# A change to a kernel

A Trainium2 kernel in raw Bass. Each change is traced through the code before it is run; then its result is given, and at the end why.

## The inputs

From the reference program:

~~~python
kernel_name = 'mk_gnn_resnorm_d2_gnn_r8_466ef2'
~~~

The reference program's inputs, by name, type and shape:

~~~text
x: float32 [6250, 512]
src: int32 [106250]
dst: int32 [106250]
L0_gnn_W_l: float32 [512, 512]
L0_gnn_b_l: float32 [512]
L0_gnn_W_r: float32 [512, 512]
L1_gnn_W_self: float32 [512, 512]
L1_gnn_b_self: float32 [512]
L1_gnn_W_neigh: float32 [512, 512]
L1_gnn_b_neigh: float32 [512]
L1_gnn_ln_gamma: float32 [512]
L1_gnn_ln_beta: float32 [512]
~~~

## The kernel

This version passes the check below. Parts that the changes do not touch are left out, as marked.

~~~python
import concourse.bass as bass
from concourse import mybir
from contextlib import ExitStack
P = 128
def gnn_two_layers(nc, x, src, dst, w_l_t, b_l, w_r_t, w_self_t, b_self, w_neigh_t, b_neigh, gamma, beta, out):
    f32, f16, bf16, i32 = mybir.dt.float32, mybir.dt.float16, mybir.dt.bfloat16, mybir.dt.int32
    ALU, ACT, AX = mybir.AluOpType, mybir.ActivationFunctionType, mybir.AxisListType
    ds = bass.ds
    N, D = x.shape
    E = src.shape[0]
    T = -(-N // P)
    LAST = N - (T - 1) * P
    KC = D // P
    U = 16
    H = U // 2
    EC = -(-(-(-E // P)) // U) * U
    EFULL, EREST = E // EC, E - E // EC * EC
    GROUP = (2, 1)
    GROUPS = [-(-(-(-E // (P * g)) + T - 1) * g // U) * U // g for g in GROUP]
    assert all((E + T * (P * g - 1)) // (P * g) <= n for n, g in zip(GROUPS, GROUP))
    CHUNKS = [n * g for n, g in zip(GROUPS, GROUP)]
    WIN = P * GROUP[0]
    NWIN = -(-E // WIN)
    WB = 4
    WP = NWIN // WB
    WREST = E - (NWIN - 1) * WIN
    assert WB * WP == NWIN and GROUPS[0] <= 512 and NWIN + T - 1 <= GROUPS[0]
    CW = max(CHUNKS)
    EPS = 1e-5
    GB = 8
    SB = 8
    PB = 4
    TW = 2 * D + 4
    XS = 14
    HS = 10
    assert D ** 0.5 * 2 ** HS < 65504
    BATCH = 7
    NOWHERE = 8191
# ... lines 39 to 41 left out
    with ctx:
        def sb(name, shape, dt):
            return ctx.enter_context(nc.sbuf_tensor(name, shape, dt))
        def sem(name):
            return ctx.enter_context(nc.semaphore(name))
# ... lines 47 to 55 left out
        flat = sb("flat", [P, 6 * EC], f32)
# ... lines 57 to 85 left out
        MB = PB
        RB = 3
        HC = EC // 2
        MARK = 2.0 ** 18
# ... lines 90 to 107 left out
        HB = 4
        PAIR = [0, 1, 2] * 5 + [1]
        assert len(PAIR) == U
        def pair_before(k):
            return next(d for d in range(1, U + 1) if PAIR[(k - d) % U] == PAIR[k])
        acc = sb("acc", [P, T, D + 1], f32)
        rdeg = sb("rdeg", [P, T], f32)
        has = sb("has", [P, T], f32)
# ... lines 116 to 121 left out
        PICK = 2 * KC * D // P
        vec = [where[:, :, :].bitcast(f32).rearrange("p a c -> p (a c)")[:, k * D:(k + 1) * D] for k in range(3)]
        vec += [edges[:, :, :].bitcast(f32).rearrange("p a c -> p (a c)")[:, k * D:(k + 1) * D] for k in range(2)]
        OB = 4
        plain = rows[:, :, :].rearrange("p b w -> p (b w)")
        own = plain[:, 0:2 * OB * D].bitcast(f32).rearrange("p (b d) -> p b d", b=OB)
# ... lines 128 to 130 left out
        mean_nb = flat[:, 0:2 * D].rearrange("p (b d) -> p b d", b=2)
        t_nb = flat[:, 2 * D:4 * D].rearrange("p (b d) -> p b d", b=2)
        t_own = flat[:, 4 * D:6 * D].rearrange("p (b d) -> p b d", b=2)
        r, y = flat[:, 6 * D:7 * D], flat[:, 7 * D:8 * D]
        hin, uout, h_t = (flat[:, k * D:(k + 1) * D] for k in (8, 7, 0))
        part_t = flat[:, 0:2 * D].rearrange("p (b d) -> p b d", b=2)
        rr = [flat[:, 2 * D:3 * D], spot[:, :, :].rearrange("p a c -> p (a c)").bitcast(f32)]
        yy = [flat[:, 3 * D:4 * D], flat[:, 4 * D:5 * D], apart[:, :, :].rearrange("p a c -> p (a c)").bitcast(f32),
              onehot[:, :, :].rearrange("p a c -> p (a c)").bitcast(f32)]
        hb = flat[:, 5 * D:7 * D].rearrange("p (b d) -> p b d", b=2)
        assert 9 * D <= 6 * EC
        u_in = [a[:, 0:D] if a.dtype == f32 else a[:, 0:D].bitcast(f32) for a in (g_loc[0], g_idx[0], g_loc[1], g_idx[1])]
        sum_a, nm_a, sq_a, sd_a, rs_a = (sb(f"{n}_a", [P, OB], f32) for n in ("sum", "nm", "sq", "sd", "rs"))
        sum_b, nm_b, sq_b, sd_b, rs_b, nb_b = (sb(f"{n}_b", [P, OB], f32) for n in ("sum", "nm", "sq", "sd", "rs", "nb"))
        st = sb("st", [P, 6], f32)
        mv = sb("mv", [P, 2], f32)
        sd = sb("sd", [P, 1], f32)
        rs = sb("rs", [P, 1], f32)
        ps = ctx.enter_context(nc.psum_tensor("ps", [P, 8, 512], f32))
        tables = [nc.dram_tensor(f"table{l}", [T * P, TW], f16, kind="Internal").ap() for l in range(2)]
        h_dram = nc.dram_tensor("h_scratch", [T * P, D], f32, kind="Internal").ap()
        u_dram = nc.dram_tensor("u_scratch", [T * P, D], f32, kind="Internal").ap()
        s_pad = sem("s_pad")
        s_edges = sem("s_edges")
        s_wins = sem("s_wins")
        s_vec = sem("s_vec")
        s_x = [sem(f"s_x{k}") for k in range(5)]
        s_iota = sem("s_iota")
        s_sel = sem("s_sel")
        s_const = sem("s_const")
        s_w = sem("s_w")
        v = sem("v")
# ... lines 163 to 188 left out
        s_deg = sem("s_deg")
        s_own = [sem(f"s_own{k}") for k in range(OB)]
# ... lines 191 to 198 left out
        s_res = sem("s_res")
        s_st = [sem(f"s_st{k}") for k in range(2)]
        s_lin = sem("s_lin")
        s_ltr = sem("s_ltr")
        s_ltc = sem("s_ltc")
        s_lproj = sem("s_lproj")
        s_lev = sem("s_lev")
        s_lst = sem("s_lst")
        s_uin = [sem(f"s_uin{k}") for k in range(OB)]
        s_ub = sem("s_ub")
        s_bb = sem("s_bb")
        s_hb = sem("s_hb")
        s_y = sem("s_y")
        s_sum = sem("s_sum")
        s_na = sem("s_na")
        s_nm = sem("s_nm")
        s_sqa = sem("s_sqa")
        s_sqb = sem("s_sqb")
        s_ra = sem("s_ra")
        s_rb = sem("s_rb")
        s_y1 = sem("s_y1")
        s_da = sem("s_da")
        s_db = sem("s_db")
        s_nb = sem("s_nb")
# ... lines 223 to 228 left out
        XG = 12
        def chunk0(layer):
            return layer * CHUNKS[0]
        def group0(layer):
            return layer * GROUPS[0]
        def slot_tiles(slots, k):
            return (T - 1 - k) // slots + 1
        def stored(layer, t, k):
            n = (t - k) // 2 + 1
            return 32 * n if layer == 0 else 32 * slot_tiles(2, k) + 16 * n
        def loaded(layer, t, k):
            return 16 * (layer * slot_tiles(OB, k) + (t - k) // OB + 1)
        def over_tiles(eng, body):
            for t in range(OB):
                body(t, t)
            with eng.Fori(1, T // OB - 1) as i:
                for k in range(OB):
                    body(OB * i + k, k)
            for t in range(T // OB * OB - OB, T):
                body(t, t % OB)
        def mod2(t, k):
            return k % 2
        FULL16 = EFULL // 16 * 16
        @block.sync
        def _(sp):
# ... lines 254 to 276 left out
            for layer in range(2):
# ... lines 278 to 280 left out
                else:
                    sp.wait_ge(lists[1]["placed"], EC)
                    for n, a in enumerate((b_l, b_self, b_neigh, gamma, beta)):
                        sp.dma_start(vec[n], a.rearrange("(o d) -> o d", o=1).to_broadcast([P, D])).then_inc(s_vec, 16)
                sp.dma_start(w_a[:], wa.rearrange("(k p) n -> p k n", p=P)).then_inc(s_w, 16)
                sp.dma_start(w_b[:], wb.rearrange("(k p) n -> p k n", p=P)).then_inc(s_w, 16)
                source = (x, h_dram)[layer]
                target = (h_dram, out)[layer]
                def load(t, k, n=P):
                    sp.dma_start(own[0:n, k, :], source[ds(t * P, n), :] if not isinstance(t, int)
                                 else source[t * P:t * P + n, :]).then_inc(s_own[k], 16)
                    if layer == 1:
                        sp.dma_start(u_in[k], u_dram[ds(t * P, P), :] if not isinstance(t, int)
                                     else u_dram[t * P:t * P + P, :]).then_inc(s_uin[k], 16)
                def tile(t, k):
                    rows_of = (lambda a: a[t * P:t * P + n, :]) if isinstance(t, int) else (lambda a: a[ds(t * P, n), :])
                    if layer == 0:
                        n = P
                        sp.wait_ge(s_res, t + 1)
                        sp.dma_start(rows_of(target), res[:, k % 2, :]).then_inc(s_st[k % 2], 16)
                        sp.dma_start(rows_of(tables[1]), res_tab[:, k % 2, :]).then_inc(s_st[k % 2], 16)
                    else:
                        n = LAST if isinstance(t, int) and t == T - 1 else P
                        if not isinstance(t, int) or t + OB < T:
                            sp.wait_ge(s_y, t + 1)
                            load(t + OB, k)
                        sp.wait_ge(s_out, t + 1)
                        sp.dma_start(rows_of(target), res[0:n, k % 2, :]).then_inc(s_st[k % 2], 16)
                        return
                    if not isinstance(t, int) or t + OB < T:
                        last = isinstance(t, int) and t + OB == T - 1
                        load(t + OB, k, LAST if last else P)
                if layer == 1:
                    for k in range(2):
                        sp.wait_ge(s_st[k], stored(0, T - 1 - (T - 1 - k) % 2, k))
                    def side(t):
                        sp.dma_start(hin, h_dram[t * P:t * P + P, :] if isinstance(t, int)
                                     else h_dram[ds(t * P, P), :]).then_inc(s_lin, 16)
                    def side_store(t):
                        sp.wait_ge(s_lev, t + 1)
                        sp.dma_start(u_dram[t * P:t * P + P, :] if isinstance(t, int)
                                     else u_dram[ds(t * P, P), :], uout).then_inc(s_lst, 16)
                    side(0)
                    with sp.Fori(1, T) as t:
                        sp.wait_ge(s_ltr, t)
                        side(t)
                        side_store(t - 1)
                    side_store(T - 1)
                    sp.wait_ge(s_lst, 16 * T)
                sp.wait_ge(s_mm, chunk0(layer) + CHUNKS[layer])
                for t in range(OB):
                    load(t, t)
                over_tiles(sp, tile)
            for k in range(2):
                sp.wait_ge(s_st[k], stored(1, T - 1 - (T - 1 - k) % 2, k))
        @block.gpsimd
        def _(pool):
            nc.gpsimd.iota(iota_node[:], pattern=[[1, P]], base=0, channel_multiplier=0,
                           allow_small_or_imprecise_dtypes=True).then_inc(s_iota, 1)
            nc.gpsimd.iota(iota_chunk[:], pattern=[[1, CW]], base=0, channel_multiplier=0,
                           allow_small_or_imprecise_dtypes=True).then_inc(s_iota, 1)
            nc.gpsimd.iota(iota_bin[:], pattern=[[1, T]], base=0, channel_multiplier=0,
                           allow_small_or_imprecise_dtypes=True).then_inc(s_iota, 1)
            nc.gpsimd.memset(tri[:], 1.0).then_inc(s_sel, 1)
            nc.gpsimd.memset(ident[:], 0.0).then_inc(s_sel, 1)
            nc.gpsimd.memset(ones[:], 1.0).then_inc(s_const, 1)
            nc.gpsimd.memset(zeros[:], 0.0)
            nc.gpsimd.memset(row_unit[:], 2.0 ** -HS)
            nc.gpsimd.memset(eps[:], EPS).then_inc(s_const, 1)
            pool.wait_ge(s_sel, 2)
            nc.gpsimd.affine_select(out=tri[:], in_=tri[:], compare_op=ALU.is_gt, fill=0.0, base=0,
                                    pattern=[[1, P]], channel_multiplier=-1).then_inc(s_const, 1)
            nc.gpsimd.affine_select(out=ident[:], in_=ident[:], compare_op=ALU.not_equal, fill=1.0, base=0,
                                    pattern=[[1, P]], channel_multiplier=-1).then_inc(s_const, 1)
            pool.wait_ge(s_scale, 1)
            with pool.Fori(0, T // BATCH) as i:
                for k in range(BATCH):
                    pool.wait_ge(s_high, BATCH * i + k + 1)
                    nc.gpsimd.tensor_copy(rows[:, k, 2 * D:2 * D + 2].bitcast(f32), scale[:, ds(BATCH * i + k, 1)])
                    nc.gpsimd.tensor_copy(rows[:, k, 2 * D + 2:2 * D + 4].bitcast(bf16)[:, 0:1],
# ... lines 361 to 363 left out
            for layer in range(2):
                if layer == 0:
                    for k in range(BATCH):
                        pool.wait_ge(s_tab[k], 16 * (T // BATCH))
                else:
                    def clear(t, k):
                        pool.wait_ge(s_mean, t + 1)
                        nc.gpsimd.tensor_copy(acc[:, ds(t, 1), :].rearrange("p o d -> p (o d)"),
                                              zeros[:]).then_inc(s_zero, 1)
                    over_tiles(pool, clear)
                    for k in range(2):
                        pool.wait_ge(s_st[k], stored(0, T - 1 - (T - 1 - k) % 2, k))
                def gathers(i, first=False):
                    for k in range(U):
                        if k % H == 0:
                            pool.wait_ge(s_idx, (layer * CHUNKS[0]) // H + 2 * i + k // H + 1)
                        if not (first and k < GB):
                            used = chunk0(layer) + U * i + k - GB + 1
                            if not isinstance(used, int):
                                used = pool.to_reg(used)
                            pool.wait_ge(s_sel, 2)
                            pool.wait_ge(s_mm, used)
                        nc.gpsimd.indirect_dma_start(
                            out=rows[:, k % GB, :], out_offset=None, in_=tables[layer][:, :],
                            in_offset=bass.IndirectOffsetOnAxis(ap=idx_ring[:, k:k + 1], axis=0),
                        ).then_inc(s_row[k % GB], 16)
                gathers(0, first=(layer == 0))
                with pool.Fori(1, CHUNKS[layer] // U) as i:
                    gathers(i)
            pool.wait_ge(s_deg, 2)
            def biases(t, k):
                if not (isinstance(t, int) and t == 0):
                    pool.wait_ge(s_ub, t)
                nc.gpsimd.tensor_scalar(hin, vec[2], has[:, ds(t, 1)], None, ALU.mult).then_inc(s_bb, 1)
                pool.wait_ge(s_bb, t + 1)
                pool.wait_ge(s_uin[k], 16 * ((t - k) // OB + 1))
                nc.gpsimd.tensor_tensor(u_in[k], u_in[k], hin, ALU.add).then_inc(s_ub, 1)
                pool.wait_ge(s_own[k], loaded(1, t, k))
                if not (isinstance(t, int) and t < 2):
                    pool.wait_ge(s_y, t - 1)
                nc.gpsimd.tensor_tensor(hb[:, k % 2, :], own[:, k, :], vec[4], ALU.add).then_inc(s_hb, 1)
            for t in range(T):
                biases(t, t % OB)
        @block.vector
        def _(dve):
            V = nc.vector
            steps = [0]
            chain = [v]
            def link(ins):
                steps[0] += 1
                ins.then_inc(chain[0], 1)
                dve.wait_ge(chain[0], steps[0])
            def loop(n, per, body, start=0):
                begun = steps[0]
                with dve.Fori(start, n) as i:
                    steps[0] = begun + (i - start) * per
                    body(i)
                steps[0] = begun + (n - start) * per
# ... lines 422 to 430 left out
            dve.wait_ge(s_const, 4)
            V.scalar_tensor_tensor(tri_mark[:], ident[:], MARK, tri[:], ALU.mult, ALU.add).then_inc(s_mark, 1)
            dve.wait_ge(s_edges, 16 * 9)
            link(V.tensor_tensor(pos[:, 0:EC], edges[:, 1, :], dst_next, ALU.is_gt))
            V.tensor_reduce(bad[:], pos[:, 0:EC], AX.X, ALU.add).then_inc(s_flag, 1)
            dve.wait_ge(s_wins, 16 * 2 * (2 * WB + 1))
            dve.wait_ge(s_iota, 3)
# ... lines 438 to 441 left out
            link(V.tensor_scalar(w_tf[:], w_ti[:], float(T - 1), None, ALU.min))
            V.scalar_tensor_tensor(w_n[:], w_tf[:, 1, :], 1.0, w_tf[:, 0, :], ALU.add, ALU.subtract).then_inc(s_wn, 1)
            dve.wait_ge(s_w0, 1)
            link(V.tensor_copy(w_0[:], ps[0:WP, 0, 0:WB]))
            link(V.tensor_tensor(w_1[:], w_0[:], w_n[:], ALU.add))
            link(V.tensor_tensor(w_d[:], w_tf[:, 0, :], w_0[:], ALU.subtract))
            for b in range(WB):
                V.tensor_scalar(win_t[:, b, :], ones[0:WP, :], w_d[:, b:b + 1], None, ALU.mult)
                link(V.tensor_scalar(w_hot[:, b, :], iota_chunk[0:WP, 0:GROUPS[0]], w_0[:, b:b + 1], None, ALU.is_ge))
                V.scalar_tensor_tensor(w_hot[:, b, :], iota_chunk[0:WP, 0:GROUPS[0]], w_1[:, b:b + 1],
                                       w_hot[:, b, :], ALU.is_lt, ALU.mult).then_inc(s_whot, 1)
            dve.wait_ge(s_flag, 2)
            V.tensor_scalar(unsorted[:], ps[0:1, 0, 64:65], 1.0, None, ALU.min).then_inc(s_flag, 1)
            group = "p (c g) -> p c g"
            def maxima(k0, k1):
                for k in range(k0, k1):
                    tiles = slice(k * XG, min((k + 1) * XG, T))
                    dve.wait_ge(s_x[k], 16)
                    link(V.tensor_reduce(top[:, tiles], acc[:, tiles, 0:D], AX.X, ALU.max, apply_absolute_value=True))
# ... lines 461 to 470 left out
            def make_mask(s, n, b):
                if n >= MB:
                    dve.wait_ge(s["used"], n - MB + 1)
                V.tensor_scalar(mask[n % MB], binf[:], iota_bin[:, b:b + 1], None, ALU.is_equal).then_inc(s["mask"], 1)
            def bin_starts(layer):
# ... lines 476 to 505 left out
                link(V.tensor_scalar(part_i, start_i, 127, None, ALU.bitwise_and))
                V.tensor_scalar(start_lo, part_i, 0.5, None, ALU.mult).then_inc(s["starts"], 1)
                dve.wait_ge(s["starts"], 1)
                link(V.memset(pos, MARK - 1.0))
            def positions(layer, beside=None):
                s = lists[layer]
                halves = "p (h c) -> p h c"
# ... lines 513 to 531 left out
            def unpack(layer):
                s, n = lists[layer], CHUNKS[layer]
                dve.wait_ge(s["placed"], EC)
                halves = "p (h c) -> p h c"
                v2i, v2h = (flat[:, k * 1024:k * 1024 + n].bitcast(i32) for k in (0, 1))
                link(V.tensor_copy(v2i.rearrange(halves, h=2), ps[:, 2:4, 0:n // 2]))
                link(V.tensor_scalar(v2h, v2i, 8, None, ALU.arith_shift_right))
                link(V.scalar_tensor_tensor(g_idx[layer][:].rearrange(halves, h=2), ps[:, 0:2, 0:n // 2], 8.0,
                                            v2h.rearrange(halves, h=2), ALU.mult, ALU.add))
                link(V.tensor_scalar(v2h, v2i, 255, None, ALU.bitwise_and))
                link(V.tensor_scalar(g_loc[layer][:], v2h, -1.0, None, ALU.add))
            dve.wait_ge(s_flag, 3)
            flag = dve.value_load(unsorted[0:1, 0:1], min_val=0, max_val=1)
            with dve.If(flag > 0):
                outer, steps[0], chain[0] = steps[0], 0, v_gen
                bin_starts(0)
                positions(0)
                def bin_column(c, k, first=False):
                    s = lists[0]
                    col = PB * c + k
                    if not first:
                        dve.wait_ge(s["placed"], col - PB + 1)
                    V.tensor_scalar(put1[:, k, :], iota_node[:], lo[:, ds(col, 1)], val1[:, ds(col, 1)],
                                    ALU.is_equal, ALU.mult)
                    V.tensor_scalar(put2[:, k, :], iota_node[:], lo[:, ds(col, 1)], val2[:, ds(col, 1)],
                                    ALU.is_equal, ALU.mult)
                    V.tensor_scalar(where[:, k, 0:CHUNKS[0]], iota_chunk[:, 0:CHUNKS[0]], hi[:, ds(col, 1)], None,
                                    ALU.is_equal).then_inc(s["where"], 1)
# ... lines 560 to 573 left out
            def low(t):
                k = t % BATCH
                dve.wait_ge(s_high, t + 1)
                V.scalar_tensor_tensor(rows[:, k, D:2 * D], acc[:, t, 0:D], inv[:, t:t + 1], rows[:, k, 0:D], ALU.mult,
                                       ALU.subtract).then_inc(s_low, 1)
            positions(1, beside=low)
            def hand_over(layer, i, half):
                V.tensor_scalar(loc_ring[:, half * H:half * H + H], g_loc[layer][:, ds(i * U + half * H, H)],
                                -1.0 if layer else 1.0, None, ALU.mult)
                V.tensor_copy(idx_ring[:, half * H:half * H + H],
                              g_idx[layer][:, ds(i * U + half * H, H)]).then_inc(s_idx, 1)
            def hot(layer, i, k, first):
                n = chunk0(layer) + U * i + k
                dve.wait_ge(s_row[k % GB], 16 * (chunk0(layer) // GB + (U // GB) * i + k // GB + 1))
                assert SB == GB
                V.tensor_scalar(onehot[:, k % SB, :], iota_node[:], loc_ring[:, k:k + 1],
                                rows[:, k % GB, 2 * D:2 * D + 2].bitcast(f32), ALU.is_equal, ALU.mult).then_inc(s_hot, 1)
            def add(layer, i, q, first=False):
                g = GROUP[layer]
                done = group0(layer) + U // g * i + q
                tile = dve.value_load(g_tile[layer][0:1, ds(U // g * i + q, 1)], min_val=0, max_val=T - 1)
                if not (first and q == 0):
                    dve.wait_ge(s_acc, done)
                dve.wait_ge(s_mm, chunk0(layer) + U * i + g * (q + 1))
                part = ps[:, 4 + 2 * (q % 2):6 + 2 * (q % 2), :].rearrange("p b c -> p (b c)")[:, 0:D + 1]
                tile_acc = acc[:, ds(tile, 1), :].rearrange("p o d -> p (o d)")
                V.tensor_tensor(tile_acc, tile_acc, part, ALU.add).then_inc(s_acc, 1)
            def spots(i, k, first):
                s, col = lists[1], U * i + k
# ... lines 603 to 613 left out
                                    iota_node[:].rearrange("p (o j) -> p o j", o=1).to_broadcast([P, PB, P]),
                                    lo_ring[:, k:k + PB].rearrange("p (b o) -> p b o", o=1).to_broadcast([P, PB, P]),
                                    ALU.is_equal).then_inc(s["spot"], PB)
                if not (first and k < PB):
                    dve.wait_ge(s["placed"], col - PB + 1)
                V.tensor_scalar(where[:, k % PB, 0:CHUNKS[1]], iota_chunk[:, 0:CHUNKS[1]], hi_ring[:, k:k + 1], None,
                                ALU.is_equal).then_inc(s["where"], 1)
            def evict(t):
                dve.wait_ge(s_lproj, t + 1)
                if not isinstance(t, int):
                    dve.wait_ge(s_lst, 16 * t)
                V.tensor_tensor(uout, ps[:, 1, :], vec[1], ALU.add).then_inc(s_lev, 1)
            def chunks(layer, i, first=False, last=False, place=False):
                g = GROUP[layer]
                for k in range(U):
                    if k % H == 0 and not (first and layer == 0 and k == 0):
                        dve.wait_ge(s_hot, chunk0(layer) + U * i + k)
                    if k == 0:
                        hand_over(layer, i, 1)
                        dve.wait_ge(s_idx, (layer * CHUNKS[0]) // H + 2 * i + 1)
                    if k == H and not last:
                        hand_over(layer, i + 1, 0)
                        dve.wait_ge(s_idx, (layer * CHUNKS[0]) // H + 2 * i + 2)
                    if place:
                        spots(i, k, first)
                    hot(layer, i, k, first and layer == 0)
                    if k % g == 0 and k // g >= 2:
                        add(layer, i, k // g - 2, first and layer == 0)
                    elif k % g == 0 and not first:
                        add(layer, i - 1, U // g - 2 + k // g)
                if last:
                    add(layer, i, U // g - 2)
                    add(layer, i, U // g - 1)
            def add_chunk(i, k):
                n = U * i + k
                tile = dve.value_load(g_tile[1][0:1, ds(n, 1)], min_val=0, max_val=T - 1)
                dve.wait_ge(s_acc, group0(1) + n)
                dve.wait_ge(s_mm, chunk0(1) + n + 1)
                part = ps[:, 2 + 2 * PAIR[k]:4 + 2 * PAIR[k], :].rearrange("p b c -> p (b c)")[:, 0:D + 1]
                tile_acc = acc[:, ds(tile, 1), :].rearrange("p o d -> p (o d)")
                V.tensor_tensor(tile_acc, tile_acc, part, ALU.add).then_inc(s_acc, 1)
            def adds(i, first=False, last=False, side=None):
                if not first:
                    dve.wait_ge(s_mm, chunk0(1) + U * i)
                hand_over(1, i, 1)
                if not first:
                    add_chunk(i - 1, U - 1)
                for k in range(U - 1):
                    if side is not None and k == U // 2 - 2:
                        evict(side)
                    if k == H - 1 and not last:
                        dve.wait_ge(s_mm, chunk0(1) + U * i + H)
                        hand_over(1, i + 1, 0)
                    add_chunk(i, k)
                if last:
                    add_chunk(i, U - 1)
            for layer in range(2):
                iters = CHUNKS[layer] // U
# ... lines 672 to 676 left out
                        chunks(0, i, place=True)
                    with dve.Fori(EC // U, iters - 1) as i:
                        chunks(0, i)
                    chunks(0, iters - 1, last=True)
                    unpack(1)
                else:
                    dve.wait_ge(s_hot, CHUNKS[0])
                    hand_over(1, 0, 0)
                    dve.wait_ge(s_zero, 7 + T)
                    adds(0, first=True)
                    adds(1, side=0)
                    with dve.Fori(2, T + 1) as i:
                        adds(i, side=i - 1)
                    with dve.Fori(T + 1, iters - 1) as i:
                        adds(i)
                    adds(iters - 1, last=True)
                dve.wait_ge(s_acc, group0(layer) + GROUPS[layer])
                link(V.tensor_scalar(rdeg[:], acc[:, :, D], 1.0, None, ALU.max))
                link(V.tensor_scalar(has[:], acc[:, :, D], 1.0, None, ALU.min))
                V.reciprocal(rdeg[:], rdeg[:]).then_inc(s_deg, 1)
                if layer == 0:
                    dve.wait_ge(s_vec, 16 * 5)
# ... lines 699 to 704 left out
                def tile(t, k):
                    steps[0] = begun + t * per
                    part, slot = ps[:, 4 + 2 * (k % 2), :], k % 2
                    dve.wait_ge(s_proj, t + 1)
                    link(V.scalar_tensor_tensor(r, vec[0], has[:, ds(t, 1)], part, ALU.mult, ALU.add))
                    link(V.tensor_tensor(r, r, own[:, k, :], ALU.add))
                    V.bn_stats(st[:], r).then_inc(v, 1)
                    steps[0] += 1
                    now = steps[0] if isinstance(steps[0], int) else dve.to_reg(steps[0])
                    dve.wait_ge(s_edges, 16 * 9)
                    dve.wait_ge(v, now)
                    V.bn_aggr(mv[:], st[:]).then_inc(s_var, 1)
                    dve.wait_ge(s_var, t + 1)
                    dve.wait_ge(s_sd, t + 1)
                    link(V.reciprocal(rs[:], sd[:]))
                    if not (isinstance(t, int) and t < 2):
                        dve.wait_ge(s_st[slot], stored(0, t - 2, slot))
                    link(V.tensor_scalar(res[:, slot, :], r, mv[:, 0:1], rs[:, 0:1], ALU.subtract, ALU.mult))
                    link(V.tensor_scalar(res_tab[:, slot, 0:D], res[:, slot, :], 2.0 ** HS, None, ALU.mult))
                    V.scalar_tensor_tensor(res_tab[:, slot, D:2 * D], res[:, slot, :], 2.0 ** HS,
                                           res_tab[:, slot, 0:D], ALU.mult, ALU.subtract).then_inc(s_res, 1)
                    if isinstance(t, int):
                        assert steps[0] == begun + (t + 1) * per, (steps[0], begun, t)
                over_tiles(dve, tile)
            def since(count, t, n):
                if not (isinstance(t, int) and t < n):
                    dve.wait_ge(count, t - n + 1)
            def relus(t, k):
                x1, col = rr[k % 2], slice(k, k + 1)
                dve.wait_ge(s_pp, t + 1)
                dve.wait_ge(s_ub, t + 1)
                since(s_sqa, t, 2)
                since(s_y1, t, 2)
                V.scalar_tensor_tensor(x1, ps[:, 4 + k, :], rdeg[:, ds(t, 1)], u_in[k], ALU.mult, ALU.add).then_inc(s_ev, 1)
                dve.wait_ge(s_ev, t + 1)
                dve.wait_ge(s_own[k], loaded(1, t, k))
                V.scalar_tensor_tensor(x1, x1, 0.0, own[:, k, :], ALU.max, ALU.add, accum_out=sum_a[:, col]).then_inc(s_sum, 1)
                dve.wait_ge(s_sum, t + 1)
                V.tensor_scalar(nm_a[:, col], sum_a[:, col], -1.0 / D, None, ALU.mult).then_inc(s_na, 1)
            def centre(t, k):
                col = slice(k, k + 1)
                dve.wait_ge(s_na, t + 1)
                since(s_out, t, OB)
                V.scalar_tensor_tensor(yy[k], rr[k % 2], nm_a[:, col], vec[3], ALU.add, ALU.mult).then_inc(s_y1, 1)
                dve.wait_ge(s_da, t + 1)
                V.reciprocal(rs_a[:, col], sd_a[:, col]).then_inc(s_ra, 1)
            def outer_sums(t, k):
                col = slice(k, k + 1)
                dve.wait_ge(s_y1, t + 1)
                dve.wait_ge(s_ra, t + 1)
                dve.wait_ge(s_hb, t + 1)
                V.scalar_tensor_tensor(yy[k], yy[k], rs_a[:, col], hb[:, k % 2, :], ALU.mult, ALU.add,
                                       accum_out=sum_b[:, col]).then_inc(s_y, 1)
                dve.wait_ge(s_y, t + 1)
                V.tensor_scalar(nm_b[:, col], sum_b[:, col], -1.0 / D, None, ALU.mult).then_inc(s_nm, 1)
            def factors(t, k):
                col = slice(k, k + 1)
                dve.wait_ge(s_db, t + 1)
                V.reciprocal(rs_b[:, col], sd_b[:, col]).then_inc(s_rb, 1)
                dve.wait_ge(s_rb, t + 1)
                V.tensor_tensor(nb_b[:, col], nm_b[:, col], rs_b[:, col], ALU.mult).then_inc(s_nb, 1)
            def norms(t, k):
                relus(t, k)
                if not (isinstance(t, int) and t < 2):
                    factors(t - 2, (k + 2) % OB)
                if not (isinstance(t, int) and t < 1):
                    outer_sums(t - 1, (k + 3) % OB)
                centre(t, k)
            over_tiles(dve, norms)
            factors(T - 2, (T - 2) % OB)
            outer_sums(T - 1, (T - 1) % OB)
            factors(T - 1, (T - 1) % OB)
        @block.tensor
        def _(pe):
            def mm(*args, **kw):
                return nc.tensor.matmul(*args, skip_group_check=True, **kw)
            pe.wait_ge(s_const, 4)
            pe.wait_ge(s_flag, 1)
            mm(ps[:, 0, 64:65], ones[:], bad[:], start=True, stop=True).then_inc(s_flag, 1)
            pe.wait_ge(s_wn, 1)
            for b in range(WB):
# ... lines 786 to 795 left out
            def prepare(layer):
# ... lines 797 to 805 left out
                pe.wait_ge(s["cs"], 1)
                mm(ps[0:T, 6, 0:1], tri[0:T, 0:T], nch[:], start=True, stop=True).then_inc(s["cscol"], 1)
                pe.wait_ge(s["past"], 1)
                half = GROUPS[layer] // 2
# ... lines 810 to 828 left out
                pe.wait_ge(s["list"], 1)
            def place(layer, col, k, start=False, stop=False):
                s, half = lists[layer], CHUNKS[layer] // 2
                pe.wait_ge(s["where"], col + 1)
                if layer:
                    pe.wait_ge(s["put"], col + 1)
                for n, put in enumerate((put1, put2)):
                    for b in range(2):
                        last = mm(ps[:, 2 * n + b, 0:half], put[:, k % PB, :],
                                  where[:, k % PB, b * half:(b + 1) * half], start=start, stop=stop)
                last.then_inc(s["placed"], 1)
# ... lines 840 to 851 left out
            def side_turn(t):
                pe.wait_ge(s_lin, 16 * (t + 1))
                if not isinstance(t, int):
                    pe.wait_ge(s_ltc, t)
                for j in range(KC):
                    last = nc.tensor.transpose(ps[:, 0, j * P:(j + 1) * P], hin[:, j * P:(j + 1) * P], ident[:])
                last.then_inc(s_ltr, 1)
            def side_product(t, j):
                if j == 0:
                    pe.wait_ge(s_ltc, t + 1)
                    if not isinstance(t, int):
                        pe.wait_ge(s_lev, t)
                last = mm(ps[:, 1, :], h_t[:, j * P:(j + 1) * P], w_b[:, j, :], start=(j == 0), stop=(j == KC - 1))
                if j == KC - 1:
                    last.then_inc(s_lproj, 1)
            def sums(layer, i, first=False, placing=None):
                g = GROUP[layer]
                for k in range(U):
# ... lines 870 to 882 left out
                    mm(ps[:, bank + 1, 0:1], lhs, row[:, 2 * D + 2:2 * D + 4].bitcast(bf16)[:, 0:1],
                       start=start, stop=stop).then_inc(s_mm, 1)
            def row_sums(i, first=False, side=None):
                for k in range(U):
                    n = U * i + k
# ... lines 888 to 896 left out
                    mm(ps[:, bank + 1, 0:1], lhs, row[:, 2 * D + 2:2 * D + 4].bitcast(bf16)[:, 0:1],
                       start=True, stop=True).then_inc(s_mm, 1)
                    if side is not None and k == 1:
                        side_turn(side)
                    if side is not None and k >= U // 2 and k % 2 == 0:
                        side_product(side, (k - U // 2) // 2)
            for layer in range(2):
# ... lines 904 to 923 left out
                def turn(t, k):
                    g = layer * T + t
                    pe.wait_ge(s_mean, g + 1)
                    if not (isinstance(g, int) and g == 0):
                        pe.wait_ge(s_tc, g)
                    for j in range(KC):
                        nc.tensor.transpose(ps[:, 0, j * P:(j + 1) * P], mean_nb[:, k % 2, j * P:(j + 1) * P], ident[:])
                    pe.wait_ge(s_own[k % OB], loaded(layer, t, k % OB))
                    for j in range(KC):
                        last = nc.tensor.transpose(ps[:, 1, j * P:(j + 1) * P], own[:, k % OB, j * P:(j + 1) * P], ident[:])
                    last.then_inc(s_tr, 1)
                def tile(t, k):
                    g = layer * T + t
                    if not (isinstance(t, int) and t == T - 1):
                        turn(t + 1, k + 1)
                    pe.wait_ge(s_tc, g + 1)
                    if not (isinstance(g, int) and g < 2):
                        pe.wait_ge(s_res, g - 1)
                    for n, (lhs, w) in enumerate(((t_nb, w_a), (t_own, w_b))):
                        for j in range(KC):
                            last = mm(ps[:, 4 + 2 * (k % 2), :], lhs[:, k % 2, j * P:(j + 1) * P], w[:, j, :],
                                      start=(n == 0 and j == 0), stop=(n == 1 and j == KC - 1))
                    last.then_inc(s_proj, 1)
                turn(0, 0)
                over_tiles(pe, tile)
            def turn_sum(t, k):
                if not (isinstance(t, int) and t < 2):
                    pe.wait_ge(s_ptc, t - 1)
                for j in range(KC):
                    last = nc.tensor.transpose(ps[:, k % 2, j * P:(j + 1) * P],
                                               acc[:, t, j * P:(j + 1) * P], ident[:])
                last.then_inc(s_pt, 1)
            def project(t, k):
                if not (isinstance(t, int) and t == T - 1):
                    turn_sum(t + 1, k + 1)
                pe.wait_ge(s_ptc, t + 1)
                if not (isinstance(t, int) and t < OB):
                    pe.wait_ge(s_ev, t - OB + 1)
                for j in range(KC):
                    last = mm(ps[:, 4 + k, :], part_t[:, k % 2, j * P:(j + 1) * P], w_a[:, j, :],
                              start=(j == 0), stop=(j == KC - 1))
                last.then_inc(s_pp, 1)
# ... lines 966 to 987 left out
            def high(i, first=False):
                for k in range(BATCH):
                    if not first:
                        act.wait_ge(s_tab[k], 16 * i)
                    nc.scalar.activation(rows[:, k, 0:D], acc[:, ds(BATCH * i + k, 1), 0:D].rearrange("p o d -> p (o d)"),
                                         ACT.Copy, scale=inv[:, ds(BATCH * i + k, 1)]).then_inc(s_high, 1)
            def clear(i):
                act.wait_ge(s_low, BATCH * i + BATCH)
                nc.scalar.activation(acc[:, BATCH * i:BATCH * i + BATCH, :] if isinstance(i, int) else acc[:, ds(BATCH * i, BATCH), :],
                                     zeros[:, 0:1].rearrange("p (a b) -> p a b", a=1).to_broadcast([P, BATCH, D + 1]),
                                     ACT.Copy).then_inc(s_zero, 1)
# ... lines 999 to 1003 left out
            def puts(c, first=False):
                s = lists[1]
                for k in range(2 * PB):
                    col = 2 * PB * c + k
                    if k % PB == 0:
                        act.wait_ge(s["spot"], col + PB)
                    if not (first and k < PB):
                        act.wait_ge(s["placed"], col - PB + 1)
                    nc.scalar.activation(put1[:, k % PB, :], spot[:, k, :], ACT.Copy, scale=val1[:, ds(col, 1)])
                    nc.scalar.activation(put2[:, k % PB, :], spot[:, k, :], ACT.Copy,
                                         scale=val2[:, ds(col, 1)]).then_inc(s["put"], 1)
# ... lines 1015 to 1018 left out
            def mean(t, k):
                if not (isinstance(t, int) and t < 2):
                    act.wait_ge(s_tr, t - 1)
                nc.scalar.activation(mean_nb[:, k % 2, :], acc[:, ds(t, 1), 0:D].rearrange("p o d -> p (o d)"),
                                     ACT.Copy, scale=rdeg[:, ds(t, 1)]).then_inc(s_mean, 1)
            def turned(t, k):
                act.wait_ge(s_tr, t + 1)
                if not (isinstance(t, int) and t < 2):
                    act.wait_ge(s_proj, t - 1)
                nc.scalar.activation(t_nb[:, k % 2, :], ps[:, 0, :], ACT.Copy)
                nc.scalar.activation(t_own[:, k % 2, :], ps[:, 1, :], ACT.Copy).then_inc(s_tc, 1)
            def tile(t, k):
                if not (isinstance(t, int) and t + 2 >= T):
                    mean(t + 2, k)
                if not (isinstance(t, int) and t + 1 >= T):
                    turned(t + 1, k + 1)
                act.wait_ge(s_var, t + 1)
                nc.scalar.activation(sd[:], mv[:, 1:2], ACT.Sqrt, bias=eps[:]).then_inc(s_sd, 1)
# ... lines 1037 to 1040 left out
            def side_turned(t):
                act.wait_ge(s_ltr, t + 1)
                if not isinstance(t, int):
                    act.wait_ge(s_lproj, t)
                nc.scalar.activation(h_t, ps[:, 0, :], ACT.Copy).then_inc(s_ltc, 1)
# ... lines 1046 to 1068 left out
            def sum_turned(t, k):
                act.wait_ge(s_pt, t + 1)
                if not (isinstance(t, int) and t < 2):
                    act.wait_ge(s_pp, t - 1)
                nc.scalar.activation(part_t[:, k % 2, :], ps[:, k % 2, :], ACT.Copy).then_inc(s_ptc, 1)
            junk = [ps[:, 2, :], ps[:, 3, :]]
            def spread_a(t, k):
                col = slice(k, k + 1)
                act.wait_ge(s_na, t + 1)
                nc.scalar.activation(junk[0], rr[k % 2], ACT.Square, bias=nm_a[:, col],
                                     accum_out=sq_a[:, col]).then_inc(s_sqa, 1)
                act.wait_ge(s_sqa, t + 1)
                nc.scalar.activation(sd_a[:, col], sq_a[:, col], ACT.Sqrt, bias=eps[:], scale=1.0 / D).then_inc(s_da, 1)
            def spread_b(t, k):
                col = slice(k, k + 1)
                act.wait_ge(s_nm, t + 1)
                nc.scalar.activation(junk[1], yy[k], ACT.Square, bias=nm_b[:, col],
                                     accum_out=sq_b[:, col]).then_inc(s_sqb, 1)
                act.wait_ge(s_sqb, t + 1)
                nc.scalar.activation(sd_b[:, col], sq_b[:, col], ACT.Sqrt, bias=eps[:], scale=1.0 / D).then_inc(s_db, 1)
            def result(t, k):
                slot, col = k % 2, slice(k, k + 1)
                act.wait_ge(s_nb, t + 1)
                act.wait_ge(s_st[slot], stored(1, t - 2, slot) if not (isinstance(t, int) and t < 2)
                            else stored(0, T - 1 - (T - 1 - slot) % 2, slot))
                nc.scalar.activation(res[:, slot, :], yy[k], ACT.Identity, scale=rs_b[:, col],
                                     bias=nb_b[:, col]).then_inc(s_out, 1)
            def finish(t, k):
                spread_a(t, k)
                if not (isinstance(t, int) and t < 2):
                    result(t - 2, (k + 2) % OB)
                if not (isinstance(t, int) and t < 1):
                    spread_b(t - 1, (k + 3) % OB)
                if not (isinstance(t, int) and t + 2 >= T):
                    sum_turned(t + 2, k + 2)
# ... lines 1104 to 1109 left out
def kernel(x, src, dst, L0_gnn_W_l, L0_gnn_b_l, L0_gnn_W_r, L1_gnn_W_self, L1_gnn_b_self, L1_gnn_W_neigh,
# ... lines 1111 to 1120 left out
    for name, a in given:
        a = np.ascontiguousarray(a)
        arrays[f"in_{name}"] = a
        args.append(nc.dram_tensor(f"in_{name}", a.shape, mybir.dt.from_np(a.dtype), kind="ExternalInput").ap())
    out = nc.dram_tensor("out_0", arrays["in_x"].shape, mybir.dt.float32, kind="ExternalOutput").ap()
# ... lines 1126 to 1129 left out
~~~

## The check

Each version is built for the chip and then run in the instruction-level simulator with its race detector on. The run must end, and the outputs must be finite and agree with the reference within bounds. A version can fail by a data race, a semaphore race, a deadlock, NaN or inf, wrong values, a read of memory that it has not written, or a refusal by the build. The simulator fills memory that was never written with NaN and refuses most reads of bytes that still belong to an earlier tile.

## Change 1, to the kernel above

~~~diff
--- before.py
+++ after.py
@@ -137,7 +137,8 @@
         rr = [flat[:, 2 * D:3 * D], spot[:, :, :].rearrange("p a c -> p (a c)").bitcast(f32)]
         yy = [flat[:, 3 * D:4 * D], flat[:, 4 * D:5 * D], apart[:, :, :].rearrange("p a c -> p (a c)").bitcast(f32),
               onehot[:, :, :].rearrange("p a c -> p (a c)").bitcast(f32)]
-        hb = flat[:, 5 * D:7 * D].rearrange("p (b d) -> p b d", b=2)
+        hb = flat[:, 5 * D:9 * D].rearrange("p (b d) -> p b d", b=OB)
+        hbout = flat[:, 2 * D:3 * D]
         assert 9 * D <= 6 * EC
         u_in = [a[:, 0:D] if a.dtype == f32 else a[:, 0:D].bitcast(f32) for a in (g_loc[0], g_idx[0], g_loc[1], g_idx[1])]
         sum_a, nm_a, sq_a, sd_a, rs_a = (sb(f"{n}_a", [P, OB], f32) for n in ("sum", "nm", "sq", "sd", "rs"))
@@ -150,6 +151,7 @@
         tables = [nc.dram_tensor(f"table{l}", [T * P, TW], f16, kind="Internal").ap() for l in range(2)]
         h_dram = nc.dram_tensor("h_scratch", [T * P, D], f32, kind="Internal").ap()
         u_dram = nc.dram_tensor("u_scratch", [T * P, D], f32, kind="Internal").ap()
+        hb_dram = nc.dram_tensor("hb_scratch", [T * P, D], f32, kind="Internal").ap()
         s_pad = sem("s_pad")
         s_edges = sem("s_edges")
         s_wins = sem("s_wins")
@@ -205,9 +207,10 @@
         s_lev = sem("s_lev")
         s_lst = sem("s_lst")
         s_uin = [sem(f"s_uin{k}") for k in range(OB)]
+        s_hbin = [sem(f"s_hbin{k}") for k in range(OB)]
+        s_lhb = sem("s_lhb")
+        s_hst = sem("s_hst")
         s_ub = sem("s_ub")
-        s_bb = sem("s_bb")
-        s_hb = sem("s_hb")
         s_y = sem("s_y")
         s_sum = sem("s_sum")
         s_na = sem("s_na")
@@ -292,6 +295,8 @@
                     if layer == 1:
                         sp.dma_start(u_in[k], u_dram[ds(t * P, P), :] if not isinstance(t, int)
                                      else u_dram[t * P:t * P + P, :]).then_inc(s_uin[k], 16)
+                        sp.dma_start(hb[:, k, :], hb_dram[ds(t * P, P), :] if not isinstance(t, int)
+                                     else hb_dram[t * P:t * P + P, :]).then_inc(s_hbin[k], 16)
                 def tile(t, k):
                     rows_of = (lambda a: a[t * P:t * P + n, :]) if isinstance(t, int) else (lambda a: a[ds(t * P, n), :])
                     if layer == 0:
@@ -320,13 +325,20 @@
                         sp.wait_ge(s_lev, t + 1)
                         sp.dma_start(u_dram[t * P:t * P + P, :] if isinstance(t, int)
                                      else u_dram[ds(t * P, P), :], uout).then_inc(s_lst, 16)
+                    def beta_store(t):
+                        sp.wait_ge(s_lhb, t + 1)
+                        sp.dma_start(hb_dram[t * P:t * P + P, :] if isinstance(t, int)
+                                     else hb_dram[ds(t * P, P), :], hbout).then_inc(s_hst, 16)
                     side(0)
                     with sp.Fori(1, T) as t:
+                        beta_store(t - 1)
                         sp.wait_ge(s_ltr, t)
                         side(t)
                         side_store(t - 1)
+                    beta_store(T - 1)
                     side_store(T - 1)
                     sp.wait_ge(s_lst, 16 * T)
+                    sp.wait_ge(s_hst, 16 * T)
                 sp.wait_ge(s_mm, chunk0(layer) + CHUNKS[layer])
                 for t in range(OB):
                     load(t, t)
@@ -390,20 +402,6 @@
                 gathers(0, first=(layer == 0))
                 with pool.Fori(1, CHUNKS[layer] // U) as i:
                     gathers(i)
-            pool.wait_ge(s_deg, 2)
-            def biases(t, k):
-                if not (isinstance(t, int) and t == 0):
-                    pool.wait_ge(s_ub, t)
-                nc.gpsimd.tensor_scalar(hin, vec[2], has[:, ds(t, 1)], None, ALU.mult).then_inc(s_bb, 1)
-                pool.wait_ge(s_bb, t + 1)
-                pool.wait_ge(s_uin[k], 16 * ((t - k) // OB + 1))
-                nc.gpsimd.tensor_tensor(u_in[k], u_in[k], hin, ALU.add).then_inc(s_ub, 1)
-                pool.wait_ge(s_own[k], loaded(1, t, k))
-                if not (isinstance(t, int) and t < 2):
-                    pool.wait_ge(s_y, t - 1)
-                nc.gpsimd.tensor_tensor(hb[:, k % 2, :], own[:, k, :], vec[4], ALU.add).then_inc(s_hb, 1)
-            for t in range(T):
-                biases(t, t % OB)
         @block.vector
         def _(dve):
             V = nc.vector
@@ -623,6 +621,11 @@
                 if not isinstance(t, int):
                     dve.wait_ge(s_lst, 16 * t)
                 V.tensor_tensor(uout, ps[:, 1, :], vec[1], ALU.add).then_inc(s_lev, 1)
+            def add_beta(t):
+                dve.wait_ge(s_lin, 16 * (t + 1))
+                if not (isinstance(t, int) and t == 0):
+                    dve.wait_ge(s_hst, 16 * t)
+                V.tensor_tensor(hbout, hin, vec[4], ALU.add).then_inc(s_lhb, 1)
             def chunks(layer, i, first=False, last=False, place=False):
                 g = GROUP[layer]
                 for k in range(U):
@@ -652,13 +655,15 @@
                 part = ps[:, 2 + 2 * PAIR[k]:4 + 2 * PAIR[k], :].rearrange("p b c -> p (b c)")[:, 0:D + 1]
                 tile_acc = acc[:, ds(tile, 1), :].rearrange("p o d -> p (o d)")
                 V.tensor_tensor(tile_acc, tile_acc, part, ALU.add).then_inc(s_acc, 1)
-            def adds(i, first=False, last=False, side=None):
+            def adds(i, first=False, last=False, side=None, beside=None):
                 if not first:
                     dve.wait_ge(s_mm, chunk0(1) + U * i)
                 hand_over(1, i, 1)
                 if not first:
                     add_chunk(i - 1, U - 1)
                 for k in range(U - 1):
+                    if beside is not None and k == 2:
+                        add_beta(beside)
                     if side is not None and k == U // 2 - 2:
                         evict(side)
                     if k == H - 1 and not last:
@@ -683,10 +688,11 @@
                     dve.wait_ge(s_hot, CHUNKS[0])
                     hand_over(1, 0, 0)
                     dve.wait_ge(s_zero, 7 + T)
-                    adds(0, first=True)
-                    adds(1, side=0)
-                    with dve.Fori(2, T + 1) as i:
-                        adds(i, side=i - 1)
+                    adds(0, first=True, beside=0)
+                    adds(1, side=0, beside=1)
+                    with dve.Fori(2, T) as i:
+                        adds(i, side=i - 1, beside=i)
+                    adds(T, side=T - 1)
                     with dve.Fori(T + 1, iters - 1) as i:
                         adds(i)
                     adds(iters - 1, last=True)
@@ -732,11 +738,13 @@
             def relus(t, k):
                 x1, col = rr[k % 2], slice(k, k + 1)
                 dve.wait_ge(s_pp, t + 1)
-                dve.wait_ge(s_ub, t + 1)
+                dve.wait_ge(s_uin[k], loaded(0, t, k))
                 since(s_sqa, t, 2)
                 since(s_y1, t, 2)
                 V.scalar_tensor_tensor(x1, ps[:, 4 + k, :], rdeg[:, ds(t, 1)], u_in[k], ALU.mult, ALU.add).then_inc(s_ev, 1)
                 dve.wait_ge(s_ev, t + 1)
+                V.scalar_tensor_tensor(x1, vec[2], has[:, ds(t, 1)], x1, ALU.mult, ALU.add).then_inc(s_ub, 1)
+                dve.wait_ge(s_ub, t + 1)
                 dve.wait_ge(s_own[k], loaded(1, t, k))
                 V.scalar_tensor_tensor(x1, x1, 0.0, own[:, k, :], ALU.max, ALU.add, accum_out=sum_a[:, col]).then_inc(s_sum, 1)
                 dve.wait_ge(s_sum, t + 1)
@@ -752,8 +760,8 @@
                 col = slice(k, k + 1)
                 dve.wait_ge(s_y1, t + 1)
                 dve.wait_ge(s_ra, t + 1)
-                dve.wait_ge(s_hb, t + 1)
-                V.scalar_tensor_tensor(yy[k], yy[k], rs_a[:, col], hb[:, k % 2, :], ALU.mult, ALU.add,
+                dve.wait_ge(s_hbin[k], loaded(0, t, k))
+                V.scalar_tensor_tensor(yy[k], yy[k], rs_a[:, col], hb[:, k, :], ALU.mult, ALU.add,
                                        accum_out=sum_b[:, col]).then_inc(s_y, 1)
                 dve.wait_ge(s_y, t + 1)
                 V.tensor_scalar(nm_b[:, col], sum_b[:, col], -1.0 / D, None, ALU.mult).then_inc(s_nm, 1)
@@ -762,7 +770,7 @@
                 dve.wait_ge(s_db, t + 1)
                 V.reciprocal(rs_b[:, col], sd_b[:, col]).then_inc(s_rb, 1)
                 dve.wait_ge(s_rb, t + 1)
-                V.tensor_tensor(nb_b[:, col], nm_b[:, col], rs_b[:, col], ALU.mult).then_inc(s_nb, 1)
+                V.tensor_scalar(nb_b[:, col], nm_b[:, col], rs_b[:, col], None, ALU.mult).then_inc(s_nb, 1)
             def norms(t, k):
                 relus(t, k)
                 if not (isinstance(t, int) and t < 2):
~~~

### Trace

1. Hunks in order.
- `hb` becomes four slots, `flat[5D:9D]`; new `hbout` is `flat[2D:3D]`.
- New DRAM tensor `hb_dram`, [T*P, D].
- New `s_hbin[0..3]`, `s_lhb`, `s_hst`; `s_bb` and `s_hb` go.
- SP `load` also brings `hb[:, k, :]`; `beta_store` is added to the side loop, with a final wait on `s_hst`.
- The Pool block `biases` goes, with its waits on `s_deg`, `s_uin`, `s_own`, `s_y`.
- DVE gains `add_beta`; `adds` gains `beside`.
- The layer-1 loop is re-cut: `Fori(2, T)` plus a static `adds(T, side=T - 1)`.
- `relus` waits on `s_uin` and adds `vec[2]*has` itself.
- `outer_sums` waits on `s_hbin[k]`; `factors` uses `tensor_scalar`.

2. Does the wider `hb` collide? `hb` slots 0 to 3 are 5D:6D, 6D:7D, 7D:8D (`uout`) and 8D:9D (`hin`). The end, 9D, fits by `assert 9 * D <= 6 * EC`. The first loads come after `sp.wait_ge(s_lst, 16 * T)` and `sp.wait_ge(s_hst, 16 * T)`. So the last DMA reads of `uout` and `hbout` have landed. `hin`'s last readers are the PE transposes, covered by `s_lev` = T through `s_lproj`, and `add_beta(T-1)`, covered by `s_lhb` = T. No collision remains there.

3. `hbout` shares bytes with `t_nb[:, 0]` and `rr[0]`. PE's layer-0 reads of `t_nb` finish before DVE passes `dve.wait_ge(s_proj, t + 1)` for T-1, which precedes layer 1 on DVE. `relus(0)` writes `rr[0]` only after `s_uin[0]` reaches 16, and that load is issued after `s_hst` = 16T. Both uses are ordered.

4. Is `hin` overwritten while `add_beta` reads it? At SP trip t=1, `beta_store(0)` waits `s_lhb >= 1`, then `s_ltr >= 1`, then `side(1)` writes `hin`. In the middle, t=20, `s_lhb >= 20` precedes `side(20)`. At t=T-1 the form is the same. `add_beta(t)` waits `s_lin >= 16*(t + 1)`. `hbout` reuse is held by `dve.wait_ge(s_hst, 16 * t)` for t at least 1. Each of these single-slot DMA streams has one transfer in flight before its next wait, so the full counts mean landing. `vec[4]` is covered by DVE's layer-0 wait `s_vec, 16 * 5`.

5. Can SP and DVE block each other? DVE in `adds(1)` does `add_beta(1)` at k=2, needing `side(1)` and `beta_store(0)`. Both SP actions need only `add_beta(0)` from `adds(0)` and PE's `side_turn(0)`. `evict(0)` then comes at k=6, and `side_store(0)` waits for it after `side(1)`. At trip t, `add_beta(t)` needs SP to have left `side_store(t-2)`, whose `evict(t-2)` was in `adds(t-1)`. No cycle appears in these printed lines. PE's calls that set `side` (904 to 923) are left out.

6. Now the re-cut loop and `uout`. The writer is:
`if not isinstance(t, int): dve.wait_ge(s_lst, 16 * t)` followed by `V.tensor_tensor(uout, ps[:, 1, :], vec[1], ALU.add).then_inc(s_lev, 1)`.
The reader is `side_store(t)`, a DMA out of `uout` that increments `s_lst` by 16.
Before the change, `Fori(2, T + 1)` with `side=i - 1` gave expressions for tiles 1 to T-1, so each waited. Only `evict(0)` was a Python integer, and it has no earlier store.
After the change, `Fori(2, T)` covers sides 1 to T-2. `adds(T, side=T - 1)` calls `evict` with a Python integer, so `isinstance(t, int)` is true and the wait for `s_lst >= 16*(T-1)` is not emitted.

7. Does anything else order `evict(T-1)` after the store of tile T-2?
- DVE: `evict(T-2)` runs in `adds(T-1)` at k=6 and raises `s_lev` to T-1. SP then issues `side_store(T-2)`, in trip T-1. DVE continues with adds, `hand_over`, and reaches `adds(T)` k=6.
- The waits on that stretch are `s_acc`, `s_mm`, and `s_lproj >= T` in `evict`.
- `s_lproj` comes from PE, whose `side_product` waits `s_ltc` and `s_lev`. `s_lev` = T-1 says the write of `uout` is done, not that the DMA has read it.
- `add_beta(T-1)` waited on `s_hst >= 16*(T-1)` before `evict(T-2)`, so it precedes the store in question.
- No later `add_beta` exists in `adds(T)`.
- The only other wait on `s_lst` is SP's final one, after `s_lev` = T.
The DMA's completion is signalled by its semaphore, as the Trainium skill's DMA page states. The read of `uout` by `side_store(T-2)` and the DVE write of `uout` for T-1 therefore have no ordering. This is a race on `flat[7D:8D]`.

8. Remaining places. In `relus` the added `scalar_tensor_tensor` waits for `s_ev` before reading `x1`, and the next waits for `s_ub`; `has` was linked when written. `rdeg` used to be ordered through Pool's `s_deg` wait and `s_ub`. That path is gone, while the layer-1 reciprocal only increments `s_deg`. The VectorE page says a same-engine read after write needs a wait, so this is a second suspicion. PE's start of `turn_sum`, and lines 699 to 704, which might wait on `s_deg`, are left out, so it stays open.

9. Slot reuse in the tail: `load(t + OB, k)` follows `s_y >= t + 1`, after `outer_sums(t)` has read `hb[k]` and `relus(t)` has read `u_in[k]`. The `hb_dram` stores have landed by `s_hst`. `nb_b` with a [P, 1] scalar is a legal form. The arithmetic keeps the old sum.

10. Weighing: deadlock, bounds and values show nothing in the printed lines. The missing `s_lst` wait in the static `evict(T - 1)` is present on every schedule as an absent ordering, whatever the actual timing. The `rdeg` question would be the same class and met later. The forecast is a data race on `uout`.

Verdict before the run: it fails with a data race (chance of passing: 5 in 100).

### Result

The version failed with a data race.

~~~text
RaceCondition: Single-core race (core 0)
WRITE(flat) without proper synchronization with prior op READ(flat) that updates s_lst to 768, but this WRITE only waited on s_lst >= 752. The prior op is SDMA packets on HWDGE queue of SP (qSPDynamicHW) engines 0,1,2,3,4,5,6,7,8,9,10,11,12,13,14,15 (#372 on engine 0).
Prior Instruction I-347 :  SP DMACopy wait:S[s_lev]>=R[SP_SP___fori_323_i_snap_326] out=[dt.float32@u_scratch_set:R[SP_tmp_335][[512, 128], [1, 512]], R64[SP_bcreg1_lo:SP_bcreg1_hi]] in=[dt.float32@flat_set+3584:[[4992, 128], [1, 512]], R64[SP_bcreg1_lo:SP_bcreg1_hi]] queue=qSPDynamicHW mode=Copy oob_is_err=True cce_op=AluOpType.bypass single_packet=False ant_dge_precooked=True  update:S[s_lst]+=16
Current Instruction I-4860 : DVE TensorTensor wait:S[s_lproj]>=49 out=[dt.float32@flat_set+3584:[[4992, 128], [1, 512]]] in=[dt.float32@ps_set+512:[[4096, 128], [1, 512]], dt.float32@where_set+512:[[1856, 128], [1, 512]]] op=AluOpType.add  update:S[s_lev]++1
~~~

## Trying a fix

Steps 6 and 7 found this: DVE's static `evict(T - 1)` rewrites `uout` after only `s_lst` 752, while I-347's read signals 768, which is 16*(T-1). The repair must supply that wait for every tile but 0, and order `rdeg`, step 8's open read after write.

~~~diff
--- before.py
+++ after.py
@@ -619,5 +619,5 @@
             def evict(t):
                 dve.wait_ge(s_lproj, t + 1)
-                if not isinstance(t, int):
+                if not (isinstance(t, int) and t == 0):
                     dve.wait_ge(s_lst, 16 * t)
                 V.tensor_tensor(uout, ps[:, 1, :], vec[1], ALU.add).then_inc(s_lev, 1)
@@ -779,4 +779,5 @@
                     outer_sums(t - 1, (k + 3) % OB)
                 centre(t, k)
+            dve.wait_ge(s_deg, 2)
             over_tiles(dve, norms)
             factors(T - 2, (T - 2) % OB)
~~~

With T = 49, `evict(48)` now waits for `s_lst` 768, the full count of the store that reads `uout`. SP issues that store after `s_lev` reaches 48, so the new wait cannot block. The wait for `s_deg` 2 is met by DVE's own two reciprocals and orders `rdeg` for `relus`. The remaining risk is a race in the layer-1 tail that the first one hid, or a left-out line that relied on Pool's removed work. Chance of passing: 87 in 100.

The patched version passed the check.

The pass confirms that the wait for tile T-1 was missing and that restoring it blocks nothing; the patched version was not run on a chip. It cures the race by making DVE wait for the preceding store before rewriting `uout`, and keeps the whole change. The `s_deg` wait was not tested alone, so the pass does not prove it necessary: lines 699 to 704 and PE's start of `turn_sum` are left out, and either may already order `rdeg` before `relus`, so whether that fault exists stays open.

## Why change 1 failed

The deciding rule comes from the DMA page of the Trainium skill: a transfer's completion is shown by its full semaphore count, so a compute write that reuses the source of an SP transfer, with no later transfer of that queue waited for, must be ordered after that count, by the engine's own wait or through another engine that has waited for it. Before the change the last tile reached `evict` as a loop expression, and the test for an integer left out only tile 0, which has no earlier store. A chip has no other ordering either, so tile T-2 of `u_dram` could receive values of tile T-1; whether the timing would strike is not run.

The trace in hindsight. The forecast was right, and steps 6 and 7 decided it. The message confirms the pair of accesses and the bytes `flat[7D:8D]`.

Steps 5 and 8 rested partly on left-out lines and said so. The second suspicion, `rdeg` read by `relus` after the removed Pool path, is not settled by the failing run, which stopped earlier, nor by the pass, since the patched version has `dve.wait_ge(s_deg, 2)` before `over_tiles(dve, norms)` and was not run without it. The pass does show that the added side loop did not deadlock.

To carry over. When a loop trip is peeled into a static call, check every helper that uses `isinstance(t, int)` to mean "first tile", since a peeled last tile then loses its buffer-reuse wait.
